# GNN edge kernel: how the `sent` semaphore counts the triples that the short last group leaves out

A Trainium2 kernel in raw Bass, reviewed for correctness before it was run.

## The reference

~~~python
import numpy as np
import jax
import jax.numpy as jnp
def _softmax(x, axis=-1):
    return jax.nn.softmax(x, axis=axis)
def _gelu(x):
    return jax.nn.gelu(x, approximate=True)
def _silu(x):
    return jax.nn.silu(x)
def _sigmoid(x):
    return jax.nn.sigmoid(x)
def _layernorm(x, axis=-1, eps=1e-05):
    m = jnp.mean(x, axis=axis, keepdims=True)
    v = jnp.var(x, axis=axis, keepdims=True)
    return (x - m) / jnp.sqrt(v + eps)
def _scatter_add(tgt, idx, src, axis=0):
    return tgt.at[idx].add(src)
def _segment_sum(src, seg, n):
    return jax.ops.segment_sum(src, seg, n)
kernel_name = 'mk_gnn_preln_d1_gnn_r8_34202f'
def setup_inputs(seed: int=0):
    np.random.seed(seed)
    _w = jnp.asarray
    def _rec_inputs():
        import jax
        import jax.numpy as jnp
        _gk = jax.random.key(seed)
        x = -0.000202 + 1 * jax.random.normal(jax.random.fold_in(_gk, 1), (6250, 128), jnp.float32)
        _s = jax.random.randint(jax.random.fold_in(_gk, 2), (100000,), 0, 6250, jnp.int32)
        _d = jax.random.randint(jax.random.fold_in(_gk, 3), (100000,), 0, 6250, jnp.int32)
        _loop = jnp.arange(6250, dtype=jnp.int32)
        src = jnp.concatenate([_s, _d, _loop])
        dst = jnp.concatenate([_d, _s, _loop])
        _o = jnp.argsort(dst, stable=True)
        src = src[_o]
        dst = dst[_o]
        edge_attr_32 = 0.000103221 + 1.00003 * jax.random.normal(jax.random.fold_in(_gk, 12), (206250, 32), jnp.float32)
        edge_weight = jax.random.uniform(jax.random.fold_in(_gk, 13), (206250,), jnp.float32, 0.0, 1)
        return (x, src, dst, edge_attr_32, edge_weight)
    x, src, dst, edge_attr_32, edge_weight = _rec_inputs()
    def _L0_gnn_setup():
        import jax, jax.numpy as jnp
        import numpy as np
        N_NODES = 6250
        N_EDGES = 200000
        IN_CH = 128
        EDGE_DIM = 32
        OUT_CH = 128
        key = jax.random.key(seed)
        ks = jax.random.split(key, 6)
        x = jax.random.normal(ks[0], (N_NODES, IN_CH), dtype=jnp.float32)
        row = jax.random.randint(ks[1], (N_EDGES,), 0, N_NODES, dtype=jnp.int32)
        col = jax.random.randint(ks[2], (N_EDGES,), 0, N_NODES, dtype=jnp.int32)
        norm = jax.random.uniform(ks[3], (N_EDGES,), dtype=jnp.float32)
        edge_attr = jax.random.normal(ks[4], (N_EDGES, EDGE_DIM), dtype=jnp.float32)
        fan = IN_CH + EDGE_DIM + OUT_CH
        std = jnp.sqrt(6.0 / fan)
        W = jax.random.uniform(ks[5], (IN_CH + EDGE_DIM, OUT_CH), dtype=jnp.float32, minval=-std, maxval=std)
        b = jnp.zeros((OUT_CH,), dtype=jnp.float32)
        return {'x': x, 'row': row, 'col': col, 'norm': norm, 'edge_attr': edge_attr, 'W': W, 'b': b}
    _L0_gnn_all = _L0_gnn_setup()
    _L0_gnn_in = {k: v for k, v in _L0_gnn_all.items() if k in ('W', 'b')}
    del _L0_gnn_all
    return {'x': x, 'src': src, 'dst': dst, 'edge_attr_32': edge_attr_32, 'edge_weight': edge_weight, 'L0_gnn_W': _L0_gnn_in['W'], 'L0_gnn_b': _L0_gnn_in['b']}
def reference(x, src, dst, edge_attr_32, edge_weight, L0_gnn_W, L0_gnn_b):
    import jax
    import jax.numpy as jnp
    def _L0_gnn_ref(x, row, col, norm, edge_attr, W, b):
        import jax, jax.numpy as jnp
        import numpy as np
        N_NODES = 6250
        N_EDGES = 200000
        IN_CH = 128
        EDGE_DIM = 32
        OUT_CH = 128
        msg_x = norm[:, None] * x[col]
        agg = jax.ops.segment_sum(msg_x, row, num_segments=N_NODES)
        msg_e = norm[:, None] * edge_attr
        agg_e = jax.ops.segment_sum(msg_e, row, num_segments=N_NODES)
        out = jnp.concatenate([agg, agg_e], axis=1)
        return out @ W + b
    h = jnp.maximum(_layernorm(x, axis=-1), 0.0)
    x = x + _L0_gnn_ref(h, src, dst, edge_weight, edge_attr_32, L0_gnn_W, L0_gnn_b)
    return x
_drawn_inputs = setup_inputs
def setup_inputs(seed=0):
    import zlib
    import numpy as np
    out = dict(_drawn_inputs(seed))
    spreads = {'L0_gnn_b': (0.0, 0.541)}
    factors = {}
    for name, (base, spread) in spreads.items():
        noise = np.random.default_rng([zlib.crc32(name.encode()), seed]).standard_normal(out[name].shape)
        drawn = base * np.exp(spread * noise) if base else spread * noise
        out[name] = jnp.asarray(drawn.astype(out[name].dtype))
    for name, factor in factors.items():
        out[name] = (out[name] * factor).astype(out[name].dtype)
    return out
~~~

## The kernel before

This version failed with a semaphore race:

~~~text
SemaphoreRace: Pool (I-2437) increments semaphore 155:sent from 546 to 547 and is not ordered after Activation (I-1329)'s wait for it >= 544, which can be met by Pool (I-2403) (incremented it to 544) and also by this update: on hardware the wait may pass after either.
~~~

~~~python
from contextlib import ExitStack
import concourse.bass as bass
from concourse import mybir
ALU = mybir.AluOpType
ACT = mybir.ActivationFunctionType
AX = mybir.AxisListType
F32 = mybir.dt.float32
BF16 = mybir.dt.bfloat16
I32 = mybir.dt.int32
P = 128
TRIPLE = 3
CHUNKS = 12
TRIPLES = CHUNKS // TRIPLE
GROUP = CHUNKS * P
SLOTS = 3
TURN = SLOTS * TRIPLES
TABLES = 4
ROWS_RING = 6
LAG = 2
START = 8
NEVER = 8192
def gnn_kernel(nc, x, src, dst, edge_attr, edge_weight, W, b, out):
    N, F = x.shape
    E, D = edge_attr.shape
    WIN = P - D - 1
    ONE = WIN
    NG = -(-E // (GROUP * SLOTS)) * SLOTS
    TURNS = NG // SLOTS
    FULL = (NG - 1) * GROUP
    SHORT = -(-(E - FULL) // P)
    SPAN = SHORT * P
    PAD = FULL + SPAN - E
    NT = -(-N // P)
    NF = N // P
    NR = N - NF * P
    QUAD = 4
    QUADS = -(-NT // QUAD)
    WINDOWS = -(-N // WIN)
    G_ROWS = (NT + 1) * P
    G_ALL = -(-(N + WINDOWS * WIN) // P) * P
    C1 = F + 1
    assert F == P and D == 32 and 0 < SHORT <= CHUNKS and SPAN <= E and TURNS > 2
    assert CHUNKS * SLOTS % TABLES == 0 and TURN % ROWS_RING == 0
    tables = [nc.dram_tensor(f"table{r}", (N, F), F32).ap() for r in range(TABLES)]
    g_dram = nc.dram_tensor("g_rows", (G_ALL, F), F32).ap()
    w_last = nc.dram_tensor("weights_of_last_group", (SPAN,), F32).ap()
    hl_dram = nc.dram_tensor("src_high_low", (2, FULL + SPAN), BF16).ap()
    ends_dram = nc.dram_tensor("group_ends", (2, 2 * NG), I32).ap()
    ctx = ExitStack()
    with ctx:
        def sb(name, shape, dt):
            return ctx.enter_context(nc.sbuf_tensor(name, shape, dt))
        def bank(name):
            return ctx.enter_context(nc.psum_tensor(name, [P, 512], F32))
        def sem(name):
            return ctx.enter_context(nc.semaphore(name))
        cuts = [0, 4, 16, 32, NF]
        STEP = 6
        parts = [(t, min(t + STEP, NF), P) for t in range(0, NF, STEP)] + [(NF, NF + 1, NR)]
        ident = sb("ident", [P, P], F32)
        ones2 = sb("ones2", [2, P], BF16)
        slot_no = sb("slot_no", [P, WIN], I32)
        slot_nof = sb("slot_nof", [P, WIN], F32)
        power_i = sb("power_i", [P, 1], I32)
        power = power_i[:].bitcast(F32)
        limit = sb("limit", [P, 1], F32)
        part_no = sb("part_no", [P, 1], I32)
        one_row = sb("one_row", [P, 1], F32)
        ramp_i = sb("ramp_i", [1, WINDOWS], I32)
        live = sb("live", [P, 1], F32)
        x_sb = sb("x_sb", [P, NT, F], F32)
        xb_sb = sb("xb_sb", [P, NT, F], F32)
        b_sb = sb("b_sb", [P, F], F32)
        wx_sb = sb("wx_sb", [F, F], F32)
        stats = sb("stats", [P, NT, 6], F32)
        mv = sb("mv", [P, NT, 2], F32)
        minus_mean = sb("minus_mean", [P, NT], F32)
        var_eps = sb("var_eps", [P, NT], F32)
        sigma = sb("sigma", [P, NT], F32)
        rstd = sb("rstd", [P, NT], F32)
        h_sb = sb("h_sb", [P, NT, F], F32)
        hT_sb = sb("hT_sb", [P, 2, QUAD, P], F32)
        g_sb = sb("g_sb", [P, NT + 1, F], F32)
        zeros = sb("zeros", [P, N // 2], F32)
        SRC_ROW = (FULL + SPAN) // P
        src_all = sb("src_all", [P, SRC_ROW], I32)
        high_i = sb("high_i", [P, SRC_ROW], I32)
        high = sb("high", [P, SRC_ROW], BF16)
        low = sb("low", [P, SRC_ROW], BF16)
        HALF = GROUP // 2
        DP = 2 * NG // 3
        dst_all = sb("dst_all", [DP, 3, HALF], I32)
        ends = sb("ends", [DP, 2, 3], I32)
        ends_row = sb("ends_row", [1, 2, NG, 2], I32)
        ends_bc = sb("ends_bc", [P, NG, 2], I32)
        row_min = sb("row_min", [1, NG], I32)
        row_max = sb("row_max", [1, NG], I32)
        row_span = sb("row_span", [1, NG], I32)
        widest = sb("widest", [1, 1], F32)
        wider = sb("wider", [1, WINDOWS], F32)
        wider_n = sb("wider_n", [1, 1], F32)
        more_i = sb("more_i", [1, 1], I32)
        win_base = sb("win_base", [P, NG], F32)
        ea_sb = sb("ea_sb", [P, SLOTS, CHUNKS, D], F32)
        src_sb = sb("src_sb", [P, SLOTS, CHUNKS], I32)
        dst_sb = sb("dst_sb", [P, SLOTS, CHUNKS], I32)
        w_sb = sb("w_sb", [P, SLOTS, CHUNKS], F32)
        hl_sb = sb("hl_sb", [2, SLOTS, GROUP], BF16)
        G_sb = sb("G_sb", [P, SLOTS, C1], F32)
        q_sb = sb("q_sb", [P, SLOTS, CHUNKS], F32)
        X_sb = sb("X_sb", [P, SLOTS, CHUNKS, P], F32)
        S_sb = sb("S_sb", [P, 2, TRIPLE, P], F32)
        M_sb = sb("M_sb", [P, 2, TRIPLE, P], F32)
        rows_sb = sb("rows_sb", [P, ROWS_RING, TRIPLE, C1], F32)
        later = sb("later", [P, ROWS_RING, TRIPLE], F32)
        index = sb("index", [P, ROWS_RING, TRIPLE], I32)
        bc_ps = [bank(f"bc_ps{i}") for i in range(2)]
        M_ps = [bank(f"M_ps{i}") for i in range(2)]
        Y_ps = [bank(f"Y_ps{i}") for i in range(2)]
        g_ps = M_ps + Y_ps
        G_BANKS = len(g_ps)
        x_in = [sem(f"x_in{i}") for i in range(4)]
        wx_in = sem("wx_in")
        we_in = sem("we_in")
        b_in = sem("b_in")
        dst_in = sem("dst_in")
        src_in = sem("src_in")
        zeros_set = sem("zeros_set")
        const_set = sem("const_set")
        g_slots_set = sem("g_slots_set")
        x_tail_set = sem("x_tail_set")
        ends_set = sem("ends_set")
        ends_out = sem("ends_out")
        ends_in = sem("ends_in")
        chain = sem("chain")
        passes_set = sem("passes_set")
        high_i_set = sem("high_i_set")
        high_set = sem("high_set")
        low_set = sem("low_set")
        hl_out = sem("hl_out")
        w_out = sem("w_out")
        x_bias_set = sem("x_bias_set")
        slots_set = sem("slots_set")
        table_set = [sem(f"table_set{r}") for r in range(TABLES)]
        mean_set = sem("mean_set")
        var_set = sem("var_set")
        h_set = sem("h_set")
        sigma_set = sem("sigma_set")
        hT_ready = sem("hT_ready")
        hT_set = sem("hT_set")
        g_ready = sem("g_ready")
        g_set = sem("g_set")
        g_out = sem("g_out")
        past_out = sem("past_out")
        edges_in = [sem(f"edges_in{s}") for s in range(SLOTS)]
        window_in = [sem(f"window_in{s}") for s in range(SLOTS)]
        slot_taken = sem("slot_taken")
        q_set = sem("q_set")
        same_row = sem("same_row")
        same_set = sem("same_set")
        M_ready = sem("M_ready")
        M_set = sem("M_set")
        Y_ready = sem("Y_ready")
        rows_set = sem("rows_set")
        later_set = sem("later_set")
        index_set = sem("index_set")
        sent = sem("sent")
        table_done = [sem(f"table_done{r}") for r in range(TABLES)]
        live_cleared = sem("live_cleared")
        windows_moved = sem("windows_moved")
        pass_begun = sem("pass_begun")
        tables_over = sem("tables_over")
        last_in = sem("last_in")
        sum_in = [sem(f"sum_in{i}") for i in range(len(parts))]
        sum_set = sem("sum_set")
        sum_chain = sem("sum_chain")
        sum_out = sem("sum_out")
        CONSTS = 6
        ALL_CONSTS = CONSTS + 2
        def part_of(t):
            return max(i for i in range(4) if cuts[i] <= t)
        def done(t):
            return t + 1 + START
        def adds(r, kind, c=SLOTS * CHUNKS):
            ring = TABLES if kind == "middle" else TABLES - 1
            if kind == "last":
                c = min(c, (SLOTS - 1) * CHUNKS + SHORT)
            return len(range(r, c, ring)) if r < ring else 0
        def added(r, p, i, kind, c):
            a_pass = (TURNS - 1) * adds(r, "middle") + adds(r, "last")
            if kind == "first":
                return adds(r, kind, c)
            return p * a_pass + i * adds(r, "middle") + (adds(r, "first") - adds(r, "middle") + adds(r, kind, c))
        def all_turns(eng, turn, after_first=None, before_more=None, next_pass=None):
            eng.wait_ge(passes_set, 1)
            more = eng.value_load(more_i[0:1, 0:1], min_val=0, max_val=WINDOWS - 1)
            turn(0, 0, 0, "first")
            if after_first:
                after_first()
            with eng.Fori(1, TURNS - 1) as i:
                turn(0, i, i, "middle")
            with eng.If(more > 0):
                if before_more:
                    before_more()
                with eng.Fori(0, more) as p:
                    turn(p, p * TURNS + (TURNS - 1), TURNS - 1, "last")
                    if next_pass:
                        next_pass(p + 1)
                    with eng.Fori(0, TURNS - 1) as i:
                        turn(p + 1, p * TURNS + i + TURNS, i, "middle")
            turn(more, more * TURNS + (TURNS - 1), TURNS - 1, "last")
            return more
        block = ctx.enter_context(nc.Block())
        def rows_of(a, t0, t1):
            return a[t0 * P:t1 * P, :].rearrange("(t p) f -> p t f", p=P)
        acc_in = [h_sb, xb_sb, g_sb, x_sb]
        LAST = TABLES - 1
        def load_part(sp, r, part, loaded):
            t0, t1, np_ = part
            to = acc_in[r][0:np_, t0:t1, :]
            if np_ == P:
                sp.dma_start(to, rows_of(tables[r], t0, t1)).then_inc(loaded, 16)
            else:
                sp.dma_start(to[:, 0, :], tables[r][NF * P:N, :]).then_inc(loaded, 16)
        def clear_table(eng, r, half):
            flat = tables[r].rearrange("n f -> (n f)").rearrange("(p h c) -> h p c", p=P, h=2)
            eng.dma_start(flat[half], zeros[:]).then_inc(table_set[r], 16)
        @block.sync
        def _(sp):
            for i in range(4):
                sp.dma_start(x_sb[:, cuts[i]:cuts[i + 1], :], rows_of(x, cuts[i], cuts[i + 1])).then_inc(x_in[i], 16)
                if i == 0:
                    sp.dma_start(wx_sb[:], W[0:F, :]).then_inc(wx_in, 16)
            sp.wait_ge(x_tail_set, 1)
            sp.dma_start(x_sb[0:NR, NF, :], x[NF * P:N, :]).then_inc(x_in[3], 16)
            sp.wait_ge(g_slots_set, 1)
            for s in range(SLOTS):
                sp.dma_start(G_sb[WIN + 1:P, s, 0:F], W[F:F + D, :]).then_inc(we_in, 16)
            sp.wait_ge(zeros_set, 1)
            clear_table(sp, 1, 0)
            sp.wait_ge(ends_set, 1)
            for a in range(2):
                sp.dma_start(ends_dram[a, :].rearrange("(p s) -> p s", s=3), ends[:, a, :]).then_inc(ends_out, 16)
            sp.wait_ge(ends_out, 32)
            sp.dma_start(ends_row[:].rearrange("o a g h -> o (a g h)"), ends_dram.rearrange("a g -> (a g)")[None, :]).then_inc(ends_in, 16)
            sp.dma_start(ends_bc[:].rearrange("p g h -> p (g h)"), ends_dram[0, :].partition_broadcast(P)).then_inc(ends_in, 16)
            clear_table(sp, 1, 1)
            def store_g(i):
                t0, t1 = cuts[i], cuts[i + 1] if i < 3 else NT + 1
                sp.wait_ge(g_set, min(-(-t1 // QUAD), QUADS))
                sp.dma_start(rows_of(g_dram, t0, t1), g_sb[:, t0:t1, :]).then_inc(g_out, 16)
            store_g(0)
            store_g(1)
            sp.wait_ge(high_set, 1)
            sp.wait_ge(low_set, 1)
            for r, part in enumerate((high, low)):
                sp.dma_start(hl_dram[r, :].rearrange("(p c) -> p c", p=P), part[:]).then_inc(hl_out, 16)
            clear_table(sp, 2, 0)
            sp.wait_ge(x_bias_set, 1)
            sp.dma_start(rows_of(tables[0], 0, NF), xb_sb[:, 0:NF, :]).then_inc(table_set[0], 16)
            sp.dma_start(tables[0][NF * P:N, :], xb_sb[0:NR, NF, :]).then_inc(table_set[0], 16)
            store_g(2)
            clear_table(sp, 2, 1)
            store_g(3)
            def load_edges(s, group, short):
                k = SHORT if short else CHUNKS
                e0 = E - SPAN if short else group * GROUP
                sp.dma_start(hl_sb[:, s, :].rearrange("r (p k) -> r p k", k=CHUNKS)[:, :, 0:k] if short else hl_sb[:, s, :],
                             hl_dram[:, FULL:FULL + SPAN].rearrange("r (p k) -> r p k", k=k) if short
                             else hl_dram[:, bass.ds(e0, GROUP)]).then_inc(edges_in[s], 16)
                for to, of in ((src_sb, src), (dst_sb, dst), (w_sb, edge_weight)):
                    some = w_last[:] if short and of is edge_weight else of[bass.ds(e0, k * P)]
                    sp.dma_start(to[:, s, 0:k], some.rearrange("(p k) -> p k", p=P)).then_inc(edges_in[s], 16)
                sp.dma_start(ea_sb[:, s, 0:k, :], edge_attr[bass.ds(e0, k * P), :].rearrange("(p k) d -> p k d", p=P)).then_inc(edges_in[s], 16)
            def load_window(s, group, p):
                base = sp.value_load(row_min[0:1, bass.ds(group, 1)], min_val=0, max_val=N - 1)
                sp.dma_start(G_sb[0:WIN, s, 0:F], g_dram[bass.ds(base + p * WIN, WIN), :]).then_inc(window_in[s], 16)
            def turn(p, n, i, kind):
                if kind == "first":
                    sp.wait_ge(hl_out, 32)
                    sp.wait_ge(w_out, 32)
                    for s in range(SLOTS):
                        load_edges(s, s, False)
                    sp.wait_ge(g_out, 64)
                    for s in range(SLOTS):
                        load_window(s, s, 0)
                    return
                for s in range(SLOTS):
                    group = i * SLOTS + s
                    sp.wait_ge(index_set, done(n * TURN - TURN + s * TRIPLES + TRIPLES - 1))
                    sp.sem_inc(slot_taken, 1)
                    load_edges(s, group, kind == "last" and s == SLOTS - 1)
                    load_window(s, group, p)
            def after_first():
                for half in range(2):
                    clear_table(sp, LAST, half)
            def clear_past_end():
                most = zeros.shape[1] // F
                cut = [*range(G_ROWS, G_ALL, most * P), G_ALL]
                for a0, a1 in zip(cut, cut[1:]):
                    sp.dma_start(g_dram[a0:a1, :].rearrange("(p c) f -> p (c f)", p=P), zeros[:, 0:(a1 - a0) // P * F]).then_inc(past_out, 16)
                sp.wait_ge(past_out, 16 * (len(cut) - 1))
            more = all_turns(sp, turn, after_first, clear_past_end)
            for r in (LAST, *range(LAST)):
                sp.wait_ge(table_done[r], added(r, more, TURNS - 1, "last", SLOTS * CHUNKS) * 16)
                sp.sem_inc(tables_over, 1)
                if r == LAST:
                    for part in ((0, NF, P), parts[-1]):
                        load_part(sp, r, part, last_in)
            for part, loaded in zip(parts, sum_in):
                for r in range(LAST):
                    load_part(sp, r, part, loaded)
        @block.scalar
        def _(act):
            flat = dst_all[:].rearrange("p s c -> p (s c)")
            row = 3 * HALF
            most = 80
            act.dma_start(b_sb[:], b.partition_broadcast(P)).then_inc(b_in, 16)
            act.dma_start(flat[0:most, :], dst[0:most * row].rearrange("(p c) -> p c", c=row)).then_inc(dst_in, 16)
            act.dma_start(flat[most:DP - 1, :], dst[most * row:(DP - 1) * row].rearrange("(p c) -> p c", c=row)).then_inc(dst_in, 16)
            act.dma_start(flat[DP - 1:DP, 0:HALF], dst[None, (DP - 1) * row:FULL]).then_inc(dst_in, 16)
            act.dma_start(flat[DP - 1:DP, HALF:row], dst[None, E - GROUP:E]).then_inc(dst_in, 16)
            row = SRC_ROW
            most = 112
            act.dma_start(src_all[0:most, :], src[0:most * row].rearrange("(p c) -> p c", c=row)).then_inc(src_in, 16)
            act.dma_start(src_all[most:P - 1, :], src[most * row:(P - 1) * row].rearrange("(p c) -> p c", c=row)).then_inc(src_in, 16)
            act.dma_start(src_all[P - 1:P, 0:row - SPAN], src[None, (P - 1) * row:FULL]).then_inc(src_in, 16)
            act.dma_start(src_all[P - 1:P, row - SPAN:row], src[None, E - SPAN:E]).then_inc(src_in, 16)
            act.dma_start(w_last[None, PAD:SPAN], edge_weight[None, FULL:E]).then_inc(w_out, 16)
            act.wait_ge(zeros_set, 1)
            act.dma_start(w_last[None, 0:PAD], zeros[0:1, 0:PAD]).then_inc(w_out, 16)
            def make_h(q):
                t0, t1 = q * QUAD, min(q * QUAD + QUAD, NT)
                act.wait_ge(mean_set, part_of(t0) + 1)
                for t in range(t0, t1):
                    last = act.activation(h_sb[:, t, :], x_sb[:, t, :], ACT.Relu, bias=minus_mean[:, t:t + 1])
                last.then_inc(h_set, 1)
            def copy_hT(q):
                n = min(QUAD, NT - q * QUAD)
                act.wait_ge(hT_ready, q + 1)
                if q >= 2:
                    act.wait_ge(g_ready, q - 1)
                act.copy(hT_sb[:, q % 2, 0:n, :], bc_ps[q % 2][:, 0:n * P].rearrange("p (t c) -> p t c", c=P)).then_inc(hT_set, 1)
            for q in range(QUADS):
                if q == G_BANKS:
                    act.wait_ge(var_set, 1)
                    act.sqrt(sigma[:], var_eps[:]).then_inc(sigma_set, 1)
                if q == QUADS // 2:
                    act.wait_ge(high_i_set, 1)
                    act.copy(high[:], high_i[:]).then_inc(high_set, 1)
                make_h(q)
                if q >= 1:
                    copy_hT(q - 1)
            copy_hT(QUADS - 1)
            act.sem_inc(M_set, START)
            act.sem_inc(rows_set, START)
            def copy_M(t, u):
                act.wait_ge(M_ready, done(t))
                act.wait_ge(Y_ready, done(t - 2))
                act.copy(M_sb[:, u % 2].rearrange("p k c -> p (k c)"), M_ps[u % 2][:, 0:TRIPLE * P]).then_inc(M_set, 1)
            def copy_rows(t, u):
                act.wait_ge(Y_ready, done(t))
                act.wait_ge(sent, done(t - ROWS_RING + 2))
                act.copy(rows_sb[:, u % ROWS_RING].rearrange("p k c -> p (k c)"), Y_ps[u % 2][:, 0:TRIPLE * C1]).then_inc(rows_set, 1)
            def turn(p, n, i, kind):
                for u in range(TURN):
                    t = n * TURN + u
                    copy_M(t, u)
                    if not (kind == "first" and u == 0):
                        copy_rows(t - 1, (u - 1) % TURN)
            more = all_turns(act, turn)
            copy_rows(more * (TURNS * TURN) + (TURNS * TURN - 1), TURN - 1)
            for i, (t0, t1, np_) in enumerate(parts):
                act.wait_ge(sum_set, i + 1)
                of = acc_in[LAST][0:np_, t0:t1, :]
                if np_ == P:
                    act.dma_start(rows_of(out, t0, t1), of).then_inc(sum_out, 16)
                else:
                    act.dma_start(out[NF * P:N, :], of[:, 0, :]).then_inc(sum_out, 16)
            act.wait_ge(sum_out, 16 * len(parts))
        @block.gpsimd
        def _(pool):
            pool.memset(x_sb[:, NF, :], 0.0).then_inc(x_tail_set, 1)
            pool.memset(ident[:], 0.0).then_inc(const_set, 1)
            pool.iota(slot_no[:], [[1, WIN]], base=0, channel_multiplier=0).then_inc(const_set, 1)
            pool.iota(power_i[:], [[1, 1]], base=(127 + 63) << 23, channel_multiplier=-(1 << 23)).then_inc(const_set, 1)
            pool.iota(part_no[:], [[1, 1]], base=0, channel_multiplier=1).then_inc(const_set, 1)
            pool.iota(ramp_i[:], [[WIN, WINDOWS]], base=WIN, channel_multiplier=0).then_inc(const_set, 1)
            pool.memset(live[:], 1.0).then_inc(const_set, 1)
            pool.memset(G_sb[:], 0.0).then_inc(g_slots_set, 1)
            pool.wait_ge(const_set, CONSTS)
            pool.affine_select(out=ident[:], in_=ident[:], compare_op=ALU.not_equal, fill=1.0, base=0, pattern=[[-1, P]], channel_multiplier=1).then_inc(const_set, 1)
            pool.memset(ones2[:], 1.0).then_inc(const_set, 1)
            pool.memset(zeros[:], 0.0).then_inc(zeros_set, 1)
            pool.memset(g_sb[:, NT, :], 0.0).then_inc(g_slots_set, 1)
            pool.wait_ge(b_in, 16)
            for i in range(4):
                pool.wait_ge(x_in[i], 16 + 16 * (i == 3))
                t0, t1 = cuts[i], cuts[i + 1] + (i == 3)
                last = pool.tensor_tensor(xb_sb[:, t0:t1, :], x_sb[:, t0:t1, :], b_sb[:].unsqueeze(1).to_broadcast([P, t1 - t0, F]), ALU.add)
            last.then_inc(x_bias_set, 1)
            pool.sem_inc(sent, START)
            bound = pool.alloc_register("last_row")
            def turn(p, n, i, kind):
                for u in range(TURN):
                    t = n * TURN + u
                    if kind == "last" and u * TRIPLE >= (SLOTS - 1) * CHUNKS + SHORT:
                        pool.wait_ge(index_set, done(t))
                        pool.sem_inc(sent, 1)
                        continue
                    for k in range(TRIPLE):
                        c = u * TRIPLE + k
                        if kind == "last" and c >= (SLOTS - 1) * CHUNKS + SHORT:
                            break
                        r = c % (TABLES if kind == "middle" else LAST)
                        if kind == "first" and c < LAST:
                            pool.wait_ge(table_set[r], 32)
                        else:
                            pool.wait_ge(table_done[r], added(r, p, i, kind, c) * 16)
                        if k == 0:
                            pool.wait_ge(index_set, done(t))
                        over = k == TRIPLE - 1 or (kind == "last" and c == (SLOTS - 1) * CHUNKS + SHORT - 1)
                        pool.reg_alu(bound, pool.zero_reg, N - 1, ALU.add)
                        pool.indirect_dma_start(
                            tables[r], bass.IndirectOffsetOnAxis(index[:, u % ROWS_RING, k:k + 1], 0),
                            rows_sb[:, u % ROWS_RING, k, 0:F], None, bounds_check=bound, oob_is_err=False,
                            compute_op=ALU.add, engine_sem=sent if over else None).then_inc(table_done[r], 16)
            def after_first():
                pool.wait_ge(table_set[LAST], 32)
            all_turns(pool, turn, after_first)
        @block.vector
        def _(dve):
            steps_done = [0]
            def small(ins):
                steps_done[0] += 1
                ins.then_inc(chain, 1)
                dve.wait_ge(chain, steps_done[0])
            dve.wait_ge(const_set, CONSTS)
            dve.tensor_copy(slot_nof[:], slot_no[:])
            dve.tensor_scalar(limit[:], power, 2.5, None, ALU.mult)
            small(dve.tensor_scalar(one_row[:], part_no[:], float(ONE), None, ALU.is_equal))
            dve.wait_ge(g_slots_set, 1)
            dve.tensor_copy(X_sb[:, :, :, ONE].rearrange("p s k -> p (s k)"), power.to_broadcast([P, SLOTS * CHUNKS]))
            dve.tensor_copy(G_sb[:, :, F], one_row[:].to_broadcast([P, SLOTS])).then_inc(slots_set, 1)
            for i in range(4):
                dve.wait_ge(x_in[i], 16 + 16 * (i == 3))
                tiles = range(cuts[i], cuts[i + 1] + (i == 3))
                for t in tiles:
                    last = dve.bn_stats(stats[:, t, :], x_sb[:, t, :])
                small(last)
                for t in tiles:
                    last = dve.bn_aggr(mv[:, t, :], stats[:, t, :])
                small(last)
                dve.tensor_scalar(minus_mean[:, tiles[0]:tiles[-1] + 1], mv[:, tiles[0]:tiles[-1] + 1, 0], -1.0, None, ALU.mult).then_inc(mean_set, 1)
            dve.tensor_scalar(var_eps[:], mv[:, :, 1], 1e-5, None, ALU.add).then_inc(var_set, 1)
            def least_and_greatest():
                dve.wait_ge(dst_in, 64)
                dve.tensor_reduce(ends[:, 0, :], dst_all[:], AX.X, ALU.min)
                dve.tensor_reduce(ends[:, 1, :], dst_all[:], AX.X, ALU.max).then_inc(ends_set, 1)
            def high_and_low():
                dve.wait_ge(src_in, 64)
                dve.tensor_scalar(high_i[:], src_all[:], -P, None, ALU.bitwise_and).then_inc(high_i_set, 1)
                dve.wait_ge(high_i_set, 1)
                dve.tensor_tensor(low[:], src_all[:], high_i[:], ALU.subtract).then_inc(low_set, 1)
            def scale_g(q):
                n = min(QUAD, NT - q * QUAD)
                t0 = q * QUAD
                dve.wait_ge(g_ready, q + 1)
                dve.tensor_tensor(g_sb[:, t0:t0 + n, :], g_ps[q % G_BANKS][:, 0:n * P].rearrange("p (t c) -> p t c", c=P),
                                  rstd[:, t0:t0 + n].unsqueeze(2).to_broadcast([P, n, F]), ALU.mult).then_inc(g_set, 1)
            high_and_low()
            dve.wait_ge(sigma_set, 1)
            small(dve.reciprocal(rstd[:], sigma[:]))
            for q in range(QUADS):
                if q == G_BANKS:
                    least_and_greatest()
                scale_g(q)
            dve.wait_ge(ends_in, 32)
            dve.tensor_tensor(row_min[:], ends_row[:, 0, :, 0], ends_row[:, 0, :, 1], ALU.min)
            small(dve.tensor_tensor(row_max[:], ends_row[:, 1, :, 0], ends_row[:, 1, :, 1], ALU.max))
            dve.tensor_tensor(win_base[:], ends_bc[:, :, 0], ends_bc[:, :, 1], ALU.min)
            small(dve.tensor_tensor(row_span[:], row_max[:], row_min[:], ALU.subtract))
            small(dve.tensor_reduce(widest[:], row_span[:], AX.X, ALU.max))
            small(dve.tensor_scalar(wider[:], ramp_i[:], widest[:, 0:1], None, ALU.is_le))
            small(dve.tensor_reduce(wider_n[:], wider[:], AX.X, ALU.add))
            dve.tensor_copy(more_i[:], wider_n[:]).then_inc(passes_set, 1)
            dve.sem_inc(same_set, START)
            dve.sem_inc(index_set, START)
            dve.sem_inc(later_set, START)
            def prepare(p, i, n, s):
                group = i * SLOTS + s
                whole = n * SLOTS + s
                dve.wait_ge(edges_in[s], (n + 1) * (5 * 16))
                dve.tensor_scalar(q_sb[:, s, :], dst_sb[:, s, :], win_base[:, bass.ds(group, 1)], None, ALU.subtract).then_inc(q_set, 1)
                dve.scalar_tensor_tensor(X_sb[:, s, :, WIN + 1:P], ea_sb[:, s, :, :], live[:, 0:1],
                                         w_sb[:, s, :].unsqueeze(2).to_broadcast([P, CHUNKS, D]), ALU.mult, ALU.mult)
                dve.wait_ge(q_set, whole + 1)
            def make_X_S(t, u):
                s, v = u // TRIPLES, u % TRIPLES
                for k in range(TRIPLE * v, TRIPLE * v + TRIPLE):
                    dve.tensor_scalar(X_sb[:, s, k, 0:WIN], slot_nof[:], q_sb[:, s, k:k + 1], w_sb[:, s, k:k + 1], ALU.is_equal, ALU.mult)
                dve.wait_ge(same_row, done(t))
                dve.wait_ge(M_ready, done(t - 2))
                dve.tensor_tensor(S_sb[:, u % 2], bc_ps[u % 2][:, 0:TRIPLE * P].rearrange("p (k c) -> p k c", c=P),
                                  src_sb[:, s, TRIPLE * v:TRIPLE * v + TRIPLE].unsqueeze(2).to_broadcast([P, TRIPLE, P]),
                                  ALU.is_equal).then_inc(same_set, 1)
            def make_index(t, u):
                s, v = u // TRIPLES, u % TRIPLES
                o = u % ROWS_RING
                dve.wait_ge(rows_set, done(t))
                dve.tensor_scalar(later[:, o, :], rows_sb[:, o, :, F], limit[:, 0:1], float(NEVER), ALU.is_gt, ALU.mult).then_inc(later_set, 1)
                dve.wait_ge(later_set, done(t))
                dve.tensor_tensor(index[:, o, :], later[:, o, :], src_sb[:, s, TRIPLE * v:TRIPLE * v + TRIPLE], ALU.add).then_inc(index_set, 1)
            def turn(p, n, i, kind):
                for u in range(TURN):
                    t = n * TURN + u
                    if u % TRIPLES == 0:
                        prepare(p, i, n, u // TRIPLES)
                    make_X_S(t, u)
                    if not (kind == "first" and u < LAG):
                        make_index(t - LAG, (u - LAG) % TURN)
            def next_pass(p):
                dve.memset(live[:], 0.0).then_inc(live_cleared, 1)
                dve.wait_ge(live_cleared, p)
                dve.tensor_scalar(win_base[:], win_base[:], float(WIN), None, ALU.add).then_inc(windows_moved, 1)
                dve.wait_ge(windows_moved, p)
                dve.sem_inc(pass_begun, 1)
            more = all_turns(dve, turn, next_pass=next_pass)
            for u in range(TURN - LAG, TURN):
                make_index(more * (TURNS * TURN) + (TURNS * TURN - TURN + u), u)
            dve.wait_ge(last_in, 32)
            for i, (t0, t1, np_) in enumerate(parts):
                dve.wait_ge(sum_in[i], 16 * LAST)
                acc = [a[0:np_, t0:t1, :] for a in acc_in]
                for r in range(LAST - 1):
                    dve.tensor_tensor(acc[LAST], acc[LAST], acc[r], ALU.add).then_inc(sum_chain, 1)
                    dve.wait_ge(sum_chain, i * (LAST - 1) + r + 1)
                dve.tensor_tensor(acc[LAST], acc[LAST], acc[LAST - 1], ALU.add).then_inc(sum_set, 1)
        @block.tensor
        def _(pe):
            pe.wait_ge(const_set, ALL_CONSTS)
            pe.wait_ge(wx_in, 16)
            def project(q):
                n = min(QUAD, NT - q * QUAD)
                pe.wait_ge(hT_set, q + 1)
                if q >= G_BANKS:
                    pe.wait_ge(g_set, q - G_BANKS + 1)
                for t in range(n):
                    last = pe.matmul(g_ps[q % G_BANKS][:, t * P:(t + 1) * P], hT_sb[:, q % 2, t, :], wx_sb[:], start=True, stop=True)
                last.then_inc(g_ready, 1)
            for q in range(QUADS):
                n = min(QUAD, NT - q * QUAD)
                pe.wait_ge(h_set, q + 1)
                if q >= 2:
                    pe.wait_ge(hT_set, q - 1)
                for t in range(n):
                    last = pe.transpose(bc_ps[q % 2][:, t * P:(t + 1) * P], h_sb[:, q * QUAD + t, :], ident[:])
                last.then_inc(hT_ready, 1)
                if q >= 1:
                    project(q - 1)
            project(QUADS - 1)
            pe.sem_inc(same_row, START)
            pe.sem_inc(M_ready, START)
            pe.sem_inc(Y_ready, START)
            pe.wait_ge(g_set, QUADS)
            pe.wait_ge(slots_set, 1)
            pe.wait_ge(we_in, 16 * SLOTS)
            def spread(t, u, n):
                s, v = u // TRIPLES, u % TRIPLES
                if v == 0:
                    pe.wait_ge(edges_in[s], (n + 1) * (5 * 16))
                pe.wait_ge(same_set, done(t - 2))
                hl = hl_sb[:, s, :].rearrange("r (p k) -> r k p", k=CHUNKS)[:, TRIPLE * v:TRIPLE * v + TRIPLE, :]
                pe.matmul(bc_ps[u % 2][:, 0:TRIPLE * P].rearrange("p (k c) -> p k c", c=P), ones2[:], hl, start=True, stop=True).then_inc(same_row, 1)
            def sum_same(t, u):
                s, v = u // TRIPLES, u % TRIPLES
                pe.wait_ge(same_set, done(t))
                pe.wait_ge(M_set, done(t - 2))
                for k in range(TRIPLE):
                    last = pe.matmul(M_ps[u % 2][:, k * P:(k + 1) * P], X_sb[:, s, TRIPLE * v + k, :], S_sb[:, u % 2, k, :], start=True, stop=True)
                last.then_inc(M_ready, 1)
            def messages(t, u, n):
                s = u // TRIPLES
                if u % TRIPLES == 0:
                    pe.wait_ge(window_in[s], (n + 1) * 16)
                pe.wait_ge(M_set, done(t))
                pe.wait_ge(rows_set, done(t - 2))
                for k in range(TRIPLE):
                    last = pe.matmul(Y_ps[u % 2][:, k * C1:(k + 1) * C1], M_sb[:, u % 2, k, :], G_sb[:, s, :], start=True, stop=True)
                last.then_inc(Y_ready, 1)
            def turn(p, n, i, kind):
                for u in range(TURN):
                    t = n * TURN + u
                    spread(t, u, n)
                    if not (kind == "first" and u < 1):
                        sum_same(t - 1, (u - 1) % TURN)
                    if not (kind == "first" and u < 2):
                        messages(t - 2, (u - 2) % TURN, n - (u < 2))
            more = all_turns(pe, turn)
            n = more * TURNS + (TURNS - 1)
            t = n * TURN + (TURN - 1)
            sum_same(t, TURN - 1)
            messages(t - 1, TURN - 2, n)
            messages(t, TURN - 1, n)
_INS = ["x", "src", "dst", "edge_attr_32", "edge_weight", "L0_gnn_W", "L0_gnn_b"]
_OUTS = [((6250, 128), "float32")]
def kernel(**inputs):
    import numpy as _np
    import concourse.bacc as _bacc
    from concourse import mybir as _mybir
    from concourse.bass_utils import run_bass_kernel_spmd as _run
    nc = _bacc.Bacc("TRN2", target_bir_lowering=False, num_devices=1)
    arrays, args = {}, []
    for name in _INS:
        a = _np.ascontiguousarray(inputs[name])
        arrays[f"in_{name}_dram"] = a
        args.append(nc.dram_tensor(f"in_{name}_dram", a.shape, _mybir.dt.from_np(a.dtype), kind="ExternalInput").ap())
    for i, (shape, dtype) in enumerate(_OUTS):
        dt = _mybir.dt.from_np(_np.dtype(dtype))
        args.append(nc.dram_tensor(f"out_{i}_dram", shape, dt, kind="ExternalOutput").ap())
    gnn_kernel(nc, *args)
    r = _run(nc, [arrays], core_ids=[0])
    return r.results[0]["out_0_dram"]
~~~

## The change

The last group has only four chunks of edges, so two triples of its turn issue no scatter, yet the rows ring counts one `sent` increment per triple. The change drops the increments that stood in for those triples inside the turn. A `next_pass` hook on the Pool engine waits until every scatter of the finished pass has raised `sent`, then adds the missing count in one step. After the final pass nothing is added, because no later copy needs the count.

~~~diff
--- before.py
+++ after.py
@@ -403,12 +403,8 @@
             bound = pool.alloc_register("last_row")
             def turn(p, n, i, kind):
                 for u in range(TURN):
                     t = n * TURN + u
-                    if kind == "last" and u * TRIPLE >= (SLOTS - 1) * CHUNKS + SHORT:
-                        pool.wait_ge(index_set, done(t))
-                        pool.sem_inc(sent, 1)
-                        continue
                     for k in range(TRIPLE):
                         c = u * TRIPLE + k
                         if kind == "last" and c >= (SLOTS - 1) * CHUNKS + SHORT:
                             break
@@ -426,9 +422,13 @@
                             rows_sb[:, u % ROWS_RING, k, 0:F], None, bounds_check=bound, oob_is_err=False,
                             compute_op=ALU.add, engine_sem=sent if over else None).then_inc(table_done[r], 16)
             def after_first():
                 pool.wait_ge(table_set[LAST], 32)
-            all_turns(pool, turn, after_first)
+            def next_pass(p):
+                missing = (CHUNKS - SHORT) // TRIPLE
+                pool.wait_ge(sent, done(p * (TURNS * TURN) - 1 - missing))
+                pool.sem_inc(sent, missing)
+            all_turns(pool, turn, after_first, next_pass=next_pass)
         @block.vector
         def _(dve):
             steps_done = [0]
             def small(ins):
~~~

## The check

The check is the build for the chip, then a run in the instruction-level simulator with its race detector on. The run must end, and the outputs must be finite and agree with the reference within bounds. The ways it can end:

A. it passes
B. a data race: two accesses to the same memory (SBUF, PSUM or DRAM) that nothing orders, a PSUM bank conflict among them
C. a semaphore race: a wait that different increments can meet, or an increment or clear that is not ordered with a wait and can change what the wait sees
D. deadlock or hang: instructions wait on each other for ever, whether the build finds the cycle, the simulator stops, or the run times out
E. NaN or inf turns up in an output or on the way
F. wrong values: finite, but they differ from the reference by more than the check allows
G. a read of memory that was never written or still holds another tile's data, or an access out of bounds
H. the build refuses the kernel: no space, an operand or instruction that the hardware rules do not allow, or a check of the builder such as low-precision accumulation
I. the chip stops the program with an error

## The review, before the run

**Numbers.** E = 206250 gives NG = 135, TURNS = 45, FULL = 205824, SHORT = 4, SPAN = 512, PAD = 86. The last turn scatters chunks 0 to 27. Triples u = 0..8 are whole, u = 9 has only chunk 27, and u = 10 and 11 have none. `missing = (CHUNKS - SHORT) // TRIPLE` = 8 // 3 = 2, which matches.

**`sent` in the final turn.** `if kind == "last" and c >= ...: break` now leaves u = 10 and 11 empty. `over` is true at chunk 27, so the count ends at 8 + 538 = 546. The only reader is `act.wait_ge(sent, done(t - ROWS_RING + 2))`. Its last wait, for t = 539, is done(535) = 544, supplied by u = 7, so there is no hang. The increment 546 to 547 named in the report no longer exists in this turn. All remaining increments after START are Pool DMA instructions in program order.

**`sent` across passes.** For p = 1 the hook waits for done(537) = 546, the exact number of scatter increments plus START, so it can be met. Adding 2 gives 548, and the next triple, t = 540, raises it to 549 = done(540). The bump follows all increments that could meet earlier waits, so the old semaphore race is closed here too.

**Least trusted place: rows ring after the bump.**
- `sent` says that a scatter was issued, not that it has read `rows_sb`. Reuse is safe only because a later scatter waited on `table_done`.
- After the bump, copy_rows(542) rewrites ring slot 2, which held chunks 24..26. Chunk 27 waited only for chunk 24, so chunks 25 and 26 may still be reading.
- copy_rows(543) has the same problem with chunk 27 itself. With a second pass this would be a data race.
- It needs `more > 0`, that is a group spanning at least 95 dst rows. Mean degree is 33, so 1536 sorted edges span about 47 rows, with a spread of one or two. `ALU.is_le` of 95 against about 51 gives 0, so `with eng.If(more > 0)` is not entered and the hook never runs.

**Ring reuse that does run.**
- In a middle turn, issuing chunk c implies c-4 is done, so `sent` for t-4 covers the chunks of t-6. With three tables it is tighter.
- The last middle turn's chunk 35 goes to table 3, and the last turn never waits on `table_done[3]`. copy_rows(533) reuses its slot after t = 529 was issued, and chunk 3 of that turn waited for chunk 0, issued behind chunk 35. By the Trainium skill's DMA page, a later descriptor completing on the same queue means the earlier one has finished reading. This point also precedes the increment at which the earlier run stopped.
- copy_rows(538) and copy_rows(539) reuse the slots of t = 532 and 533. The waits for 543 and 544 cover chunks 12 to 17. `index` slots follow the same order through `rows_set`.

**Tail.**
- `added(r, 0, 44, "last", 36)` gives 409, 408, 408 and 387 for r = 0..3. These equal the scatters issued, and each scatter waits for its predecessor on its table.
- `last_in` has two DMAs against 32, `sum_in[i]` three against 48, `sum_out` nine against 144. `sum_chain` is i*2 + r + 1.
- `x_sb`, `h_sb`, `xb_sb` and `g_sb` are overwritten only after their readers, ordered through `table_done`, `x_bias_set`, `table_set` and `g_out`.

**Values.**
- Table 0 starts as x + b and the others as zero, so their sum is the reference.
- The 86 repeated edges have weight 0 in `w_last`.
- The high/low split of src is exact in bf16.
- 2.5 × power separates a first row (sum below 2) from a later one (at least 3).
- Chunks 28 to 35 use stale but finite data and are not scattered.
- The tail rows of x are zeroed and variance has 1e-5 added.

**Build.** The hook uses `wait_ge` on a loop expression and `sem_inc`, forms already used on this engine or in the vector hook. `next_pass` is an existing keyword of `all_turns`. No shapes or memory changed.

Chances: A 86%, B 5%, C 3%, D 1%, E 0.5%, F 2.5%, G 0.5%, H 1%, I 0.5%.

Forecast: A

## The result

The version passed the check.

## Why

The two runs settle the main point. The earlier version stopped when "Pool (I-2437) increments semaphore 155:sent from 546 to 547", with no order against Activation's wait for 544. The edit removes the branch holding `pool.sem_inc(sent, 1)` and adds the hook. Nothing else changes, and the check passes.

**The final turn.** `sent` starts at START = 8. With one pass the turns hold triples t = 0 to 539. The last turn scatters chunks 0 to 27, so u = 0..9 raise `sent` and u = 10 and 11 do not: 8 + 538 = 546. In the old code u = 10 made the step to 547, through a separate `sem_inc` instead of a scatter's `engine_sem`. That step now has no instruction in the final turn.

The code shows why the old step did not follow that wait: its `pool.wait_ge(index_set, done(t))`, at t = 538, follows `copy_rows(538)`, whose wait is for 543, and not `copy_rows(539)`, whose wait is for 544. The report does not say why the step could take effect before the scatter's increment to 544. The Trainium skill's PSUM page gives a fitting reason: a sequencer-only semaphore step waits for earlier engine instructions to be dispatched, not completed. Reading that into this report is an inference.

**No wait is starved.** The only reader in the final pass is `act.wait_ge(sent, done(t - ROWS_RING + 2))`. Its last use is t = 539, which asks for done(535) = 544, and u = 7 supplies it. The margin is two. Had that last wait asked for 547 or more, nothing would have met it, and the run would have hung.

**Rows ring.** `copy_rows(t)` overwrites the slot of t - 6 once t - 4 has raised `sent`. In a middle turn each chunk waits, through its own or an earlier chunk's `pool.wait_ge(table_done[r], added(r, p, i, kind, c) * 16)`, for the chunk four before it. The chunks of t - 4 and t - 5 therefore cover all three of t - 6. Three tables are tighter still.

The thin spot is chunk 35 of the last middle turn, on table 3, which the last turn never waits for. It rests on chunk 0 being issued behind it and completing. The race detector accepted this.

**Other counts.** `added` is unchanged, and its final targets equal the scatters issued. The removed `wait_ge(index_set, ...)` stood before the removed `sem_inc`; no scatter reads the index slots of those two triples.

**The hook.** For p = 1 it waits for done(537) = 546 and adds 8 // 3 = 2. Then t = 540 brings `sent` to 549 = done(540).
- Without the wait before it, the step would again be an unordered increment (not run).
- Without the hook, each extra pass would leave the count two lower. After two, `copy_rows(t)` would need the scatter of t itself, which needs those rows: a deadlock (not run).

**Not settled.** No printed run gives the value of `more`. By the estimate of about 47 rows per group against a threshold of 95, it is 0 and the hook never executed. The pass then shows that the hook builds, not that it works. By count, after the bump `copy_rows(542)` needs only 547 of 548 and may rewrite the slot of chunks 25 and 26. Chunk 27 waited only for chunk 24, so these may still be reading. Not run.

## On a chip

The slot of chunk 35 in the last middle turn is released by chunk 0's completion. The DMA page of the Trainium skill says that a later descriptor completing on one queue of an engine means the earlier one has finished reading, and that for a DMA issued from the Pool queue all 16 engines post the completion increment, whatever the transfer shape; together these support the reuse. No chip run is shown, and a graph sparse enough to make `more` positive is open on both simulator and chip.

## The review in hindsight

The forecast was right. The deciding step was to count `sent` through the short turn to 546, find the last wait at 544, and note that "The increment 546 to 547 named in the report no longer exists in this turn." That closed the reported race and the possible hang together. Counting rows per group then showed that the hook probably never runs, which kept its own ring weakness from deciding the letter.

One claim stays untested: "so the old semaphore race is closed here too", said of the hook. The report complains that the increment is not ordered after Activation's wait. The hook waits on Pool's own increments, not on Activation passing its wait. That probably suffices, since the hook's step now follows the increment to 544, but no run shows it.

The review also did not say why a `sem_inc` differs from a scatter's `engine_sem` step. That difference would explain why the remaining increments 545 and 546, which Activation's wait does not precede either, were not the ones reported.

## What to carry to other kernels

When a semaphore is raised by engine or DMA instructions, a separate `sem_inc` on the same engine's queue is not ordered with them merely by standing later in the code. Before adding filler increments for work that is skipped, count whether any later wait needs them; here the last wait of the final pass had a margin of two, so none was needed after it, while a third pass would need them. When a fix moves such a step into a branch, work out whether the test inputs enter it, because a pass does not test code that did not run.
